# A change to a kernel

A Trainium2 kernel in Tile. Each change is traced through the code before it is run; then its result is given, and at the end why.

## The inputs

From the reference program:

~~~python
kernel_name = 'mk_gnn_preln_d1_gnn_r8_c1a144'
def setup_inputs(seed: int=0):
    np.random.seed(seed)
    _w = jnp.asarray
    def _rec_inputs():
        import jax
        import jax.numpy as jnp
        _gk = jax.random.key(seed)
        x = -0.0005121 + 1.001 * jax.random.normal(jax.random.fold_in(_gk, 1), (12500, 64), jnp.float32)
        _s = jax.random.randint(jax.random.fold_in(_gk, 2), (200000,), 0, 12500, jnp.int32)
        _d = jax.random.randint(jax.random.fold_in(_gk, 3), (200000,), 0, 12500, jnp.int32)
        _loop = jnp.arange(12500, dtype=jnp.int32)
        src = jnp.concatenate([_s, _d, _loop])
        dst = jnp.concatenate([_d, _s, _loop])
        _o = jnp.argsort(dst, stable=True)
        src = src[_o]
        dst = dst[_o]
        edge_attr_32 = -9.77346e-05 + 0.999888 * jax.random.normal(jax.random.fold_in(_gk, 12), (412500, 32), jnp.float32)
        return (x, src, dst, edge_attr_32)
    x, src, dst, edge_attr_32 = _rec_inputs()
    def _L0_gnn_setup():
        import jax, jax.numpy as jnp
        import numpy as np
        N_NODES = 6250
        N_EDGES = 200000
        NODE_DIM = 64
        EDGE_DIM = 32
        UNITS = 64
        def _glorot(key, shape):
            fan_in, fan_out = (shape[0], shape[1])
            lim = jnp.sqrt(6.0 / (fan_in + fan_out))
            return jax.random.uniform(key, shape, jnp.float32, -lim, lim)
        key = jax.random.key(seed)
        ks = jax.random.split(key, 16)
        msg_in = 2 * NODE_DIM + EDGE_DIM
        upd_in = NODE_DIM + UNITS
        return {'node_features': jax.random.normal(ks[0], (N_NODES, NODE_DIM), jnp.float32), 'edge_features': jax.random.normal(ks[1], (N_EDGES, EDGE_DIM), jnp.float32), 'senders': jax.random.randint(ks[2], (N_EDGES,), 0, N_NODES, jnp.int32), 'receivers': jnp.sort(jax.random.randint(ks[3], (N_EDGES,), 0, N_NODES, jnp.int32)), 'W1': _glorot(ks[4], (msg_in, UNITS)), 'b1': jnp.zeros((UNITS,), jnp.float32), 'W2': _glorot(ks[5], (UNITS, UNITS)), 'b2': jnp.zeros((UNITS,), jnp.float32), 'Wa1': _glorot(ks[6], (msg_in, UNITS)), 'ba1': jnp.zeros((UNITS,), jnp.float32), 'Wa2': _glorot(ks[7], (UNITS, 1)), 'ba2': jnp.zeros((1,), jnp.float32), 'Wu1': _glorot(ks[8], (upd_in, UNITS)), 'bu1': jnp.zeros((UNITS,), jnp.float32), 'Wu2': _glorot(ks[9], (UNITS, UNITS)), 'bu2': jnp.zeros((UNITS,), jnp.float32)}
    _L0_gnn_all = _L0_gnn_setup()
    _L0_gnn_in = {k: v for k, v in _L0_gnn_all.items() if k in ('W1', 'b1', 'W2', 'b2', 'Wa1', 'ba1', 'Wa2', 'ba2', 'Wu1', 'bu1', 'Wu2', 'bu2')}
    del _L0_gnn_all
    return {'x': x, 'src': src, 'dst': dst, 'edge_attr_32': edge_attr_32, 'L0_gnn_W1': _L0_gnn_in['W1'], 'L0_gnn_b1': _L0_gnn_in['b1'], 'L0_gnn_W2': _L0_gnn_in['W2'], 'L0_gnn_b2': _L0_gnn_in['b2'], 'L0_gnn_Wa1': _L0_gnn_in['Wa1'], 'L0_gnn_ba1': _L0_gnn_in['ba1'], 'L0_gnn_Wa2': _L0_gnn_in['Wa2'], 'L0_gnn_ba2': _L0_gnn_in['ba2'], 'L0_gnn_Wu1': _L0_gnn_in['Wu1'], 'L0_gnn_bu1': _L0_gnn_in['bu1'], 'L0_gnn_Wu2': _L0_gnn_in['Wu2'], 'L0_gnn_bu2': _L0_gnn_in['bu2']}
~~~

## The kernel

This version passes the check below. Parts that the changes do not touch are left out, as marked.

~~~python
from contextlib import ExitStack
import concourse.bass as bass
import concourse.tile as tile
from concourse import bass_isa, mybir
from concourse._compat import with_exitstack
from concourse.masks import make_identity
F32 = mybir.dt.float32
I32 = mybir.dt.int32
AF = mybir.ActivationFunctionType
ALU = mybir.AluOpType
AX = mybir.AxisListType
ENG = mybir.EngineType
PSUM = bass.MemoryType.PSUM
DRAM = bass.MemoryType.DRAM
P = 128
EP = 128
D = 64
DE = 32
U = 64
C = 2 * U
S1 = U + 1
K = 8
G = 16
R = 32
SHIFT = 8
W = R + SHIFT
WR = 64
H = K // 2
E2 = H * EP
B = 4
ACTS = 6
WINS = 3
NQ = 4
NC = 8
TABLES = 4
RAW = 4
STEP = 24
WARM = 3
ROUND = 12582912.0
WIDE = 128
EPS = 1e-5
NEG = -3.0e38
BIG = 3.0e38
PARTS = [("pair", 4 * C), ("we", C), ("bias", C), ("wu2h", 2 * D), ("wa2", U), ("bu2", D), ("w2b", U), ("wu1a", U), ("wu2", D), ("ba2", 1), ("w_bup", 2 * U), ("bu1", 1)]
HALVED = 3
WHY = "a receiver's number; windows past the last node are padded"
@with_exitstack
def gnn_kernel(ctx: ExitStack, tc: tile.TileContext, n_edges, x, src, dst, dst_row, first, edge,
               weights, out):
    nc = tc.nc
    NB = x.shape[0] // P
    T = src.shape[1]
    NG = T // K
    NP = NB * P
    CB = 14 if NB % 14 == 0 else 2
    full = n_edges // EP
    const = ctx.enter_context(tc.tile_pool(name="const", bufs=1))
    dram = ctx.enter_context(tc.tile_pool(name="dram", bufs=1, space=DRAM))
    ts_d = dram.tile([NP, C], F32, name="ts_d")
    tr_d = dram.tile([NP + WR, C], F32, name="tr_d")
    bu_d = dram.tile([U, NB, P], F32, name="bu_d")
    NT = -(-NB // NC)
    bq_d = dram.tile([NT, P, P // 2 * NC], F32, name="bq_d")
    xb_d = dram.tile([NT, P, NC * D], F32, name="xb_d")
    ident = const.tile([P, P], F32, name="ident")
    make_identity(nc, ident)
    w_all = const.tile([P, sum(n for _, n in PARTS)], F32, name="w_all")
    part, at = {}, 0
# ... lines 69 to 78 left out
    src_full = const.tile([P, T], I32, name="src_sb")
    src_sb = src_full[:EP]
    base_sb = const.tile([1, NG + 1], I32, name="base_sb")
    iota_w = const.tile([P, 2, W], F32, name="iota_w")
    nc.gpsimd.iota(iota_w, pattern=[[-SHIFT, 2], [1, W]], base=0, channel_multiplier=0,
                   allow_small_or_imprecise_dtypes=True)
    iota_p = const.tile([P, 1], F32, name="iota_p")
# ... lines 86 to 88 left out
    real = const.tile([EP, K], F32, name="real")
# ... lines 90 to 92 left out
    unreal = const.tile([EP, K], F32, name="unreal")
    nc.vector.tensor_scalar(unreal, real, 1.0, BIG, op0=ALU.subtract, op1=ALU.mult)
    zero = const.tile([P, P], F32, name="zero")
    nc.vector.memset(zero, 0.0)
    ones = const.tile([P, P], F32, name="ones")
    nc.vector.memset(ones, 1.0)
    starts = list(range(0, NG - 11, B)) + [NG - 11, NG - 9] + list(range(NG - 7, NG))
    NS = len(starts)
    nmax = const.tile([P, NS + 1], F32, name="nmax")
    nc.vector.memset(nmax[:, 0:1], BIG)
    total = const.tile([P, 1], F32, name="total")
    nc.vector.memset(total, 0.0)
    start = const.tile([P, 2], F32, name="start")
    nc.vector.memset(start[:, 0:1], 0.0)
    nc.vector.memset(start[:, 1:2], BIG)
    bases = const.tile([33, NG + 1], I32, name="bases")
    nc.vector.memset(bases[0:1, NG:], 0)
    nc.vector.memset(bases[32:33, NG:], 0)
    acts = [const.tile([EP, K, S1], F32, name=f"acts{i}") for i in range(ACTS)]
    for a in acts:
        nc.vector.memset(a[:, :, U:S1], 1.0)
    wins = [const.tile([P, 2, 2, C], F32, name=f"wins{i}") for i in range(WINS)]
    for w in wins:
        nc.vector.memset(w, 0.0)
    stack = const.tile([2 * D, C], F32, name="stack")
    w2t = const.tile([U, S1], F32, name="w2t")
    w2u = const.tile([S1, 2, U], F32, name="w2u")
    dloc = const.tile([EP, T], F32, name="dloc")
    bj = const.tile([P, NG, 2], F32, name="bj")
    hT = const.tile([2 * D, NB // 2, P], F32, name="hT")
    far = const.tile([EP, 3], F32, name="far")
    wrong = const.tile([EP, 1], I32, name="wrong")
    gather = ctx.enter_context(tc.tile_pool(name="gather", bufs=6))
    with tc.tile_pool(name="node1", bufs=1) as node1, \
            tc.tile_pool(name="node", bufs=2) as node, \
            tc.tile_pool(name="node_ps", bufs=2, space=PSUM) as node_ps:
        x_v = x.rearrange("(p b) d -> p b d", b=NB)
        nc.sync.dma_start(src_full[:, :RAW * K], src[:, :RAW * K])
        raws = [gather.tile([P, K, C], F32, name="gs").rearrange("p k c -> p (k c)").rearrange(
# ... lines 132 to 140 left out
        for c, n in chunks:
            xc = node.tile([P, CB, D], F32, name="xc", bufs=min(len(chunks), 8))[:, :n, :]
# ... lines 143 to 149 left out
        dst_full = node1.tile([P, T], I32, name="dst_sb")
        nc.sync.dma_start(dst_full, dst)
        dst_sb = dst_full[:EP]
        base_full = node1.tile([P, NG], I32, name="base_p")
# ... lines 154 to 156 left out
        pin = tc.keep_in_program_order
        def windows():
# ... lines 159 to 171 left out
            fall = node1.tile([EP, NG - 1], F32, name="fall")
            pin(nc.vector.tensor_tensor(fall, base_p[:, :NG - 1], base_p[:, 1:], ALU.subtract))
            pin(nc.vector.tensor_reduce(far[:, 2:3], fall, AX.X, ALU.max))
        eps = node1.tile([P, 1], F32, name="eps")
        nc.vector.memset(eps, EPS)
        pin(nc.scalar.activation(node1.tile([P, 1], F32, name="spare"), eps, AF.Sqrt))
        xms, sqs, rstds, hs, tss = ({} for _ in range(5))
        def squares(i):
            subtract(i)
            square(i)
        def subtract(i):
            n = chunks[i][1]
            total = node.tile([P, CB], F32, name="total")[:, :n]
            pin(nc.vector.tensor_reduce(total, xcs[i], AX.X, ALU.add))
            xm = xms[i] = xcs[i]
            pin(nc.vector.scalar_tensor_tensor(xm, total[:, :, None].to_broadcast([P, n, D]), -1.0 / D,
                                               xcs[i], op0=ALU.mult, op1=ALU.add))
        def square(i):
            n = chunks[i][1]
            sq = sqs[i] = node.tile([P, CB, D], F32, name="sq", bufs=3)[:, :n, :]
            pin(nc.scalar.activation(sq, xms[i], AF.Square))
        def totals(i):
            n = chunks[i][1]
            rstd = rstds[i] = node.tile([P, CB], F32, name="rstd")[:, :n]
            pin(nc.vector.tensor_reduce(rstd, sqs.pop(i), AX.X, ALU.add))
        def deviation(i):
            pin(nc.scalar.activation(rstds[i], rstds[i], AF.Sqrt, bias=eps, scale=1.0 / D))
        def normal(i):
            n = chunks[i][1]
            rstd = rstds.pop(i)
            pin(nc.vector.reciprocal(rstd, rstd))
            h = hs[i] = node.tile([P, CB, D], F32, name="h")[:, :n, :]
            pin(nc.vector.scalar_tensor_tensor(h, xms.pop(i), 0.0,
                                               rstd[:, :, None].to_broadcast([P, n, D]),
                                               op0=ALU.max, op1=ALU.mult))
        def transpose(i):
            c, nn = chunks[i]
            h = hs.pop(i)
            pts = []
            for b in range(0, nn, 8):
                n = min(8, nn - b)
                pt = node_ps.tile([P, 4, P], F32, name="pt")
                for k in range(n // 2):
                    pin(nc.tensor.transpose(pt[:, k, :], h[:, b + 2 * k:b + 2 * k + 2, :], ident))
                q = (c + b) // 2
                pin(nc.scalar.copy(hT[:, q:q + n // 2, :], pt[:, :n // 2, :]))
        def rows_of(pn, r, c, m):
            for k in range(m // 2):
                for h in range(2):
                    rows = slice(h * D, (h + 1) * D)
                    pin(nc.tensor.matmul(pn[:, h, k, :], hT[rows, c // 2 + k, :],
                                         w_pair[rows, r, h * C:(h + 1) * C], start=True, stop=True))
        def senders(i, first, last):
            c, nn = chunks[i]
            last = min(last, nn)
            if first == 0:
                tss[i] = node.tile([P, CB, C], F32, name="ts")[:, :nn, :]
            ts = tss[i]
            for b in range(first, last, 8):
                m = min(8, last - b)
                pn = node_ps.tile([P, 2, 4, C], F32, name="pn", bufs=3)
# ... lines 233 to 237 left out
        def products():
            w2t_ps = node_ps.tile([P, 4, P], F32, name="pt")[:U, 0, :S1]
            pin(nc.tensor.transpose(w2t_ps, w2b, ident[:S1, :S1]))
            pin(nc.scalar.copy(w2t, w2t_ps))
            w2u_ps = node_ps.tile([P, 4, P], F32, name="pt")[:S1, 0, :U]
            pin(nc.tensor.matmul(w2u_ps, w2t, wu1a, start=True, stop=True))
            pin(nc.scalar.copy(w2u, w2u_ps[:, None, :].to_broadcast([S1, 2, U])))
            for w in wins:
                for r in range(2):
                    rows = slice(WR + r * DE, WR + (r + 1) * DE)
                    pin(nc.scalar.copy(w[rows, :, r, :], we[rows, None, :].to_broadcast([DE, 2, C])))
        RD = 2 * K
        raw_sum, raw_dev = ([node1.tile([P, RD], F32, name=f"{k}{a}") for a in range(RAW // 2)]
# ... lines 251 to 253 left out
        def raw_center(a):
            pin(nc.vector.tensor_reduce(raw_sum[a], flats[a], AX.X, ALU.add))
            pin(nc.vector.scalar_tensor_tensor(flats[a], raw_sum[a][:, :, None].to_broadcast([P, RD, D]), -1.0 / D,
                                               flats[a], op0=ALU.mult, op1=ALU.add))
            sq = raw_sq[a] = node_ps.tile([P, 2, 4, C], F32, name="pn", bufs=3).rearrange(
                "p h k c -> p (h k c)").rearrange("p (r d) -> p r d", d=D)
            pin(nc.scalar.activation(sq, flats[a], AF.Square))
        def raw_total(a):
            pin(nc.vector.tensor_reduce(raw_dev[a], raw_sq.pop(a), AX.X, ALU.add))
            pin(nc.scalar.activation(raw_dev[a], raw_dev[a], AF.Sqrt, bias=eps, scale=1.0 / D))
        def raw_normal(a):
            pin(nc.vector.reciprocal(raw_dev[a], raw_dev[a]))
            pin(nc.vector.scalar_tensor_tensor(flats[a], flats[a], 0.0, raw_dev[a][:, :, None].to_broadcast([P, RD, D]),
                                               op0=ALU.max, op1=ALU.mult))
        def raw_turn(a):
            for r in range(2):
                pt = node_ps.tile([P, 4, P], F32, name="pt")
                for k in range(4):
                    pin(nc.tensor.transpose(pt[:, k, :], raws[a][:, r, 2 * k:2 * k + 2, :], ident))
                pin(nc.scalar.copy(raws[a][:, r, :, :], pt))
# ... lines 274 to 304 left out
        for c, nn in chunks:
            if c in raw_work:
                raw_work[c]()
            tr = node.tile([P, CB, C], F32, name="tr")[:, :nn, :]
            for b in range(0, nn, 8):
                n = min(8, nn - b)
                pn = node_ps.tile([P, 2, 4, C], F32, name="pn", bufs=3)
# ... lines 312 to 323 left out
def tile_bias(tc, c, first, v, work, ps, bus):
    nc = tc.nc
    pin = tc.keep_in_program_order
    m = min(NC, v["NB"] - c)
    if first:
        bus[c] = work.tile([U, P * NC], F32, name="bu", bufs=1)[:, :P * m]
    elif m <= 4:
        return
    i = 0 if first else 4
    n = min(4, m - i)
    pb = ps.tile([P, 4, P], F32, name="mt")[:, :n // 2, :]
    pin(nc.tensor.matmul(pb, v["w_bup"], v["hT"][:, (c + i) // 2:(c + i + n) // 2, :], start=True, stop=True))
    to = bus[c].rearrange("u (h p b) -> u h p b", h=2, b=m)
    for b in range(i, i + n):
        r = b % 2
        if b >= i + 2 and m // 2 > 1:
            continue
        q = 2 if m // 2 > 1 else 1
        rows = slice(r * U, (r + 1) * U)
        pin(nc.vector.tensor_scalar(
            to[:, :, :, b:b + 2 * q - 1:2],
            pb[rows, (b - i) // 2:(b - i) // 2 + q, :].rearrange("u q (h p) -> u h p q", h=2),
            v["bu1"][rows], None, op0=ALU.add))
def tile_bias_out(tc, c, v, bus):
    m = min(NC, v["NB"] - c)
    for h in range(2):
        tc.nc.sync.dma_start(v["bq_d"][c // NC, h * U:(h + 1) * U, :P // 2 * m],
                             bus[c][:, h * P // 2 * m:(h + 1) * P // 2 * m])
def halves(ap, c, n, h, NB):
    return ap.rearrange("(h p b) d -> h p b d", h=2, b=NB)[h, :, c:c + n, :].rearrange("p (k i) d -> p k (i d)", k=2)
def tile_rest(tc, c, step, v, work, rest):
    nc = tc.nc
    n = min(NC, v["NB"] - c)
    if step == 0:
        xt = rest[c] = work.tile([P, 4 * P], F32, name="xt", bufs=1)[:, :n * D]
        for h in range(2):
            nc.sync.dma_start(xt[:, h * n // 2 * D:(h + 1) * n // 2 * D], halves(v["x"], c, n, h, v["NB"]))
    elif step == 1:
        xv = rest[c].rearrange("p (b d) -> p b d", d=D)
        tc.keep_in_program_order(
            nc.vector.tensor_tensor(xv, xv, v["bu2_r"][:, None, :].to_broadcast([P, n, D]), ALU.add))
    else:
        nc.sync.dma_start(v["xb_d"][c // NC, :, :n * D], rest.pop(c))
def one_pass(tc, n_edges, v):
    nc = tc.nc
    NB, T, NG, NP, NT = (v[k] for k in ("NB", "T", "NG", "NP", "NT"))
# ... lines 370 to 374 left out
    wa2, ba2_c, w2b, wu1a, wu2h, we, gather = (
        v[k] for k in ("wa2", "ba2_c", "w2b", "wu1a", "wu2h", "we", "gather"))
    AHEAD = 2
    starts, NS, nmax, total, start, ones, bases, acts, wins, stack, w2u = (
        v[k] for k in ("starts", "NS", "nmax", "total", "start", "ones", "bases", "acts", "wins",
                       "stack", "w2u"))
    batch = [sum(1 for i in starts if i <= g) - 1 for g in range(NG)]
    size = [e - i for i, e in zip(starts, starts[1:] + [NG])]
    pin = tc.keep_in_program_order
    with ExitStack() as ctx:
        keep = ctx.enter_context(tc.tile_pool(name="keep", bufs=1))
        NH = NP // 2
        sums = keep.tile([P, NH + 2 * W], F32, name="sums")
        stand = keep.tile([P, NH + 2 * W], F32, name="stand")
        base_lo, base_hi = bases[0:1], bases[32:33]
        scale = keep.tile([P, NS], F32, name="scale")
        inv = keep.tile([P, 1], F32, name="inv")
        eos = [keep.tile([P, NQ * H * P], F32, name=f"eo{i}") for i in range(2)]
        dbs = keep.tile([P, NQ * H * P], F32, name="dbs")
        hT = v["hT"].rearrange("d b p -> d (b p)")
        with tc.tile_pool(name="work2", bufs=2) as work2, \
                tc.tile_pool(name="small", bufs=3) as small, \
                tc.tile_pool(name="pre_ps", bufs=AHEAD + 1, space=PSUM) as pre_ps, \
                tc.tile_pool(name="one_ps", bufs=1, space=PSUM) as one_ps:
            pes, gss, lgs, ps_, psums, sps, pps, ees, mts, sms = ({} for _ in range(10))
            at_sp, at_lo, at_hi, bus, rest = {}, {}, {}, {}, {}
            tr_w = bass.AP(tensor=tr_d.tensor, offset=tr_d.offset,
                           ap=[[C, NP + WR - SHIFT], [SHIFT * C, 2], [1, C]])
            def registers(g, engine, at, base=base_sb, top=NP - 1):
                n = min(NQ, NG + (base is not base_sb) - g)
                _, regs = nc.values_load_multi_w_load_instructions(
                    base[0:1, g:g + n], engines=[engine], min_val=0, max_val=top,
                    skip_runtime_bounds_check_because=WHY)
                for i in range(n):
                    at[g + i] = regs[i]
            def load(g):
                t = g * K
                if g % NQ == 0:
                    registers(g, ENG.SP, at_sp)
                full = None if g < RAW else gather.tile([P, K, C], F32, name="gs")
                gss[g] = full
                for j in range(0 if g < RAW else K):
                    rows = WIDE if j == 3 else EP
                    nc.gpsimd.indirect_dma_start(
                        out=full[:rows, j, :], out_offset=None, in_=ts_d[:, :],
                        in_offset=bass.IndirectOffsetOnAxis(ap=src_full[:rows, t + j:t + j + 1], axis=0))
                if g % NQ == 0:
                    n = min(NQ, NG - g) * E2
                    eo = eos[g // NQ % 2]
                    i = g // NQ % 2
                    db = dbs[i * WR:(i + 1) * WR].bitcast(I32)
                    for i in range(g, min(g + NQ, NG)):
                        e = slice((i - g) * E2, (i - g + 1) * E2)
                        ees[i] = eo[:, e], db[:, e]
                    nc.sync.dma_start(eo[WR:, :n],
                                      edge[:, g * E2:g * E2 + n])
                    for r in range(2):
                        nc.sync.dma_start(
                            db[r * R:(r + 1) * R, :n],
                            bass.AP(tensor=dst_row.tensor, offset=dst_row[r:r + 1, g * E2:].offset,
                                    ap=[[0, R], [1, n]]))
                eo, db = ees.pop(g)
                win = wins[g % WINS]
                for r in range(2):
                    nc.sync.dma_start(win[r * R:(r + 1) * R, :, r, :],
                                      tr_w[bass.ds(at_sp[g], R), :, :])
                for h in range(2):
                    e = slice(h * E2 // 2, (h + 1) * E2 // 2)
                    pin(nc.vector.tensor_scalar(eo[:WR, e], db[:, e], bj[g // NQ % 2 * WR:(g // NQ % 2 + 1) * WR, g, h:h + 1], None,
                                                op0=ALU.is_equal))
                pe = pes[g] = pre_ps.tile([P, K, C], F32, name="pe")[:EP]
                for q in range(H):
                    pin(nc.tensor.matmul(pe[:, 2 * q:2 * q + 2, :], eo[:, q * EP:(q + 1) * EP],
                                         win[:, q // 2, :, :], start=True,
                                         stop=g >= RAW))
                    if g < RAW:
                        turned = v["raws"][g // 2][:, g % 2].rearrange("p k d -> p (k d)")
                        pin(nc.tensor.matmul(pe[:, 2 * q:2 * q + 2, :], turned[:, q * EP:(q + 1) * EP],
                                             v["w_pair"][:, 0], start=False, stop=True))
            def begin(g):
                gs = gss.pop(g)
                sm = sms[g] = work2.tile([EP, K, C], F32, name="sm", bufs=2)
                if g < RAW:
                    pin(nc.vector.tensor_copy(sm, pes[g]))
                else:
                    pin(nc.vector.tensor_tensor(sm, pes[g], gs, ALU.add))
                pin(nc.scalar.activation(pes[g], sm, AF.Tanh))
            def end(g, then=None):
                s = batch[g]
                if g == starts[s]:
                    lgs[s] = small.tile([EP, B * K], F32, name="lg")
                gs, th = sms.pop(g), pes.pop(g)
                def message():
                    pin(nc.vector.scalar_tensor_tensor(acts[g % ACTS][:, :, 0:U], th[:, :, U:C], 1.0,
                                                       gs[:, :, U:C], op0=ALU.add, op1=ALU.mult))
                if g < NG - 1:
                    message()
                att = th[:, :, 0:U]
                pin(nc.vector.scalar_tensor_tensor(att, th[:, :, 0:U], 1.0, gs[:, :, 0:U],
                                                   op0=ALU.add, op1=ALU.mult))
                pin(nc.vector.tensor_tensor(att, att, wa2[:EP, None, :].to_broadcast([EP, K, U]),
                                            ALU.mult))
                k = (g - starts[s]) * K
                pin(nc.vector.tensor_reduce(lgs[s][:, k:k + K], att, AX.X, ALU.add))
                if then:
                    then()
                if g == starts[s] + size[s] - 1:
                    mts[s] = top(s)
                if g == NG - 1:
                    message()
            def top(s):
                n = size[s] * K
                lg = lgs[s]
                pin(nc.vector.tensor_tensor(lg[:, :n], lg[:, :n], ba2_c[:EP].to_broadcast([EP, n]), ALU.add))
                if s == NS - 1:
                    pin(nc.vector.tensor_tensor(lg[:, n - K:n], lg[:, n - K:n], real, ALU.mult))
                    pin(nc.vector.tensor_tensor(lg[:, n - K:n], lg[:, n - K:n], unreal, ALU.add))
                mx = small.tile([EP, 1], F32, name="mx")
                pin(nc.vector.tensor_reduce(mx, lg[:, :n], AX.X, ALU.max))
                mt = one_ps.tile([P, 4, P], F32, name="mt")[:, 0, :EP]
                pin(nc.tensor.transpose(mt, mx.to_broadcast([EP, P]), ident[:EP, :EP]))
                return mt
            def weigh(s):
                n = size[s] * K
                gm = small.tile([P, 1], F32, name="gm")
                pin(nc.vector.tensor_reduce(gm, mts.pop(s), AX.X, ALU.max, negate=True))
                pin(nc.vector.tensor_tensor(nmax[:, s + 1:s + 2], gm, nmax[:, s:s + 1], ALU.min))
                fall = small.tile([P, 1], F32, name="fall")
                pin(nc.vector.tensor_tensor(fall, nmax[:, s + 1:s + 2], nmax[:, s:s + 1], ALU.subtract))
                pin(nc.scalar.activation(scale[:, s:s + 1], fall, AF.Exp))
                p = ps_[s] = small.tile([EP, B * K], F32, name="p")
                psum = small.tile([EP, 1], F32, name="psum")
                pin(nc.scalar.activation(p[:, :n], lgs.pop(s)[:, :n], AF.Exp, bias=nmax[:EP, s + 1:s + 2],
                                         accum_out=psum))
                psums[s] = psum
            bank = one_ps.tile([P, 4, P], F32, name="sp").rearrange("p k c -> p (k c)")
# ... lines 511 to 513 left out
            def by_node(g):
                k = (g - starts[batch[g]]) * K
                wt = work2.tile([EP, K, W], F32, name="wt")
                p = ps_[batch[g]]
                pin(nc.vector.tensor_tensor(
                    same.rearrange("p (r h) w -> p r h w", r=2), iota_ps[:, :, None, :].to_broadcast([EP, 2, H, W]),
                    dloc[:, g * K:(g + 1) * K].rearrange("p (r h) -> p r h", r=2)[:, :, :, None].to_broadcast(
                        [EP, 2, H, W]), ALU.is_equal))
                pin(nc.vector.tensor_tensor(wt, same, p[:, k:k + K, None].to_broadcast([EP, K, W]), ALU.mult))
                sp = sps[g] = bank[:S1, :W]
                for j in range(K):
                    pin(nc.tensor.matmul(sp, acts[g % ACTS][:, j, :], wt[:, j, :],
                                         start=j == 0, stop=j == K - 1))
            def out_of(g):
                sp = sps[g]
                ss = sps[g] = work2.tile([S1, W], F32, name="ss")
                pin(nc.vector.tensor_copy(ss, sp))
            def project(g):
                pp = pps[g] = one_ps.tile([P, 4, P], F32, name="mt")[:, 0, :W]
                pin(nc.tensor.matmul(pp, w2u.rearrange("s h u -> s (h u)"), sps.pop(g),
                                     start=True, stop=True))
            def put(g, part=None):
                if g % NQ == 0 and g not in at_lo:
                    registers(g, ENG.DVE, at_lo, base_lo, NH + W)
                    registers(g, ENG.DVE, at_hi, base_hi, NH + W)
                s = batch[g]
                for h, at in enumerate((at_lo, at_hi)):
                    rows, cols = slice(h * U, (h + 1) * U), bass.ds(at[g], W)
                    if part != "stand":
                        pp = pps[g]
                        if g == starts[s]:
                            pin(nc.vector.scalar_tensor_tensor(sums[rows, cols], sums[rows, cols],
                                                               scale[rows, s:s + 1], pp[rows],
                                                               op0=ALU.mult, op1=ALU.add))
                        else:
                            pin(nc.vector.tensor_tensor(sums[rows, cols], sums[rows, cols], pp[rows],
                                                        ALU.add))
                    if part != "sums":
                        pin(nc.vector.tensor_copy(stand[rows, cols],
                                                  nmax[rows, s + 1:s + 2].to_broadcast([U, W])))
            assert NB % 2 == 0 and NT <= 13
            bs, xs, spare = {}, {}, {}
            def width(t):
                return min(NC, NB - t * NC)
            def inputs(t):
                n = P // 2 * NC
                if t < 8:
                    i = (t // 4 + (NG - 1) // NQ + 1) % 2
                    bs[t], xs[t] = eos[i][:, t % 4 * n:(t % 4 + 1) * n], hT[:, t * n:(t + 1) * n]
                else:
                    gs = gather.tile([P, K, C], F32, name="gs").rearrange("p k c -> p (k c)")
                    bs[t], xs[t] = gs[:, :n], gs[:, n:]
                m = width(t)
                bs[t], xs[t] = bs[t][:, :P // 2 * m], xs[t][:, :m * D]
                nc.sync.dma_start(bs[t], bq_d[t, :, :P // 2 * m])
                nc.sync.dma_start(xs[t], xb_d[t, :, :m * D])
            at, weighed = [None, None], [0]
            def weigh_upto(s):
                while weighed[0] <= s:
                    weigh(weighed[0])
                    weighed[0] += 1
            def totals(s):
                pin(nc.vector.scalar_tensor_tensor(total[:EP], total[:EP], scale[:EP, s:s + 1], psums.pop(s),
                                                   op0=ALU.mult, op1=ALU.add))
            def sum_up(g):
                one, two = at
                if one is not None:
                    out_of(one)
                yield
                if two is not None:
                    put(two)
                yield
                if one is not None:
                    project(one)
                if g is not None:
                    s = batch[g]
                    weigh_upto(s)
                    if g == starts[s]:
                        totals(s)
                    by_node(g)
                at[:] = g, one
                yield
            for g in range(AHEAD):
                load(g)
            done = 0
            for g in range(NG):
                more = None
                if done <= g - B - 1 or g >= NG - 14 and done < g - 3 or g >= NG - 8 and done < g - 2 or \
                        g >= NG - 6 and done < g - 1 or g >= NG - 4 and done < g:
                    more, done = sum_up(done), done + 1
                if more and g == NG - 1:
                    next(more)
                begin(g)
                if more and g < NG - 1:
                    next(more)
                if g < 4:
# ... lines 610 to 619 left out
                if 0 <= t < NT and r in (1, 5):
                    tile_bias(tc, t * NC, r == 1, v, work2, one_ps, bus)
# ... lines 622 to 625 left out
                end(g)
                if batch[g] and g == starts[batch[g]]:
                    weigh_upto(batch[g] - 1)
                if g in (NG - 15, NG - 9, NG - 7, NG - 5):
                    for _ in sum_up(done):
                        pass
                    done += 1
                    if g == starts[batch[g]] + size[batch[g]] - 1:
                        weigh_upto(batch[g])
                for t in {NG - 5: [0, 1], NG - 4: [2, 3], NG - 2: range(4, NT)}.get(g, []):
                    inputs(t)
                if g == min(30, NG):
                    pin(nc.vector.tensor_reduce(far[:, 0:1], dloc, AX.X, ALU.max))
                    pin(nc.vector.tensor_scalar(far[:, 0:1], far[:, 0:1], -float(R - 1), None,
                                                op0=ALU.add))
                if g == min(40, NG):
                    pin(nc.vector.tensor_reduce(far[:, 1:2], dloc, AX.X, ALU.min, negate=True))
                if g == min(46, NG):
                    worst = small.tile([EP, 1], F32, name="worst", bufs=1)
                    pin(nc.vector.tensor_reduce(worst, far, AX.X, ALU.max))
                    worst_ps = one_ps.tile([P, 4, P], F32, name="mt")[:EP, 0, :EP]
                    pin(nc.tensor.transpose(worst_ps, worst.to_broadcast([EP, EP]), ident[:EP, :EP]))
                if g == min(47, NG):
                    pin(nc.vector.tensor_reduce(worst, worst_ps, AX.X, ALU.max))
                    pin(nc.vector.tensor_scalar(wrong, worst, 0.0, None, op0=ALU.is_gt))
                if 0 <= t < NT:
                    if r == 7:
                        tile_bias_out(tc, t * NC, v, bus)
                    elif r in (0, 3, 6):
                        tile_rest(tc, t * NC, r // 3, v, work2, rest)
            tc.mark_branch_hint_location("again", "LikelyTaken",
                                         engines=[ENG.SP, ENG.DVE, ENG.PE, ENG.Activation])
            def factors():
                fac = stand[:, W:W + NH]
                pin(nc.scalar.activation(fac, fac, AF.Exp, bias=last, scale=-1.0))
            two, one = at[1], at[0]
            end(NG - 1, then=lambda: put(two))
            out_of(one)
            weigh_upto(NS - 1)
            totals(NS - 1)
            project(one)
# ... lines 667 to 672 left out
            free = [work2.tile([P, K, C], F32, name="sm", bufs=2).rearrange("p k c -> p (k c)") for _ in range(2)]
            free.append(hT[:, 8 * P // 2 * NC:8 * P // 2 * NC + K * C])
            uts, outs = ([f[:, i * P // 2 * NC:(i + 1) * P // 2 * NC] for f in free] for i in range(2))
            free_ps = [pre_ps.tile([P, K, C], F32, name="pe").rearrange("p k c -> p (k c)") for _ in range(3)]
            sv, fv = (t[:, W:W + NH].rearrange("f (p b) -> f p b", b=NB) for t in (sums, stand))
            pos = {}
            def first(t):
                n = width(t)
                ut, at = uts[t % 3][:, :P // 2 * n], slice(t * NC, t * NC + n)
                pin(nc.vector.scalar_tensor_tensor(ut.rearrange("u (p b) -> u p b", b=n), sv[:, :, at], inv,
                                                   fv[:, :, at], op0=ALU.mult, op1=ALU.mult))
                pin(nc.gpsimd.tensor_tensor(ut, ut, bs.pop(t), ALU.add))
            def silu(t):
                ut = uts[t % 3][:, :P // 2 * width(t)]
                pin(nc.scalar.activation(ut, ut, AF.Silu))
            def second(t):
                n = width(t) // 2
                uv = uts[t % 3][:, :P * n].rearrange("u (m i) -> u i m", i=n)
                po = pos[t] = free_ps[t % 3][:, :H * 2 * D].rearrange("p (i h d) -> p i h d", h=2, d=D)[:, :n]
                for i in range(n):
                    pin(nc.tensor.matmul(po[:, i, :, :], uv[:, i], wu2h, start=True, stop=True))
            def rest(t):
                n = width(t)
                res = outs[t % 3][:, :n * D]
                rv, xv = (a.rearrange("p (h i d) -> p i h d", h=2, d=D) for a in (res, xs.pop(t)))
                pin(nc.vector.tensor_tensor(rv, pos.pop(t), xv, ALU.add))
                for h in range(2):
                    nc.sync.dma_start(halves(v["out"], t * NC, n, h, NB), res[:, h * n // 2 * D:(h + 1) * n // 2 * D])
            all_ps = one_ps.tile([P, 4, P], F32, name="mt")[:, 0, :]
            pin(nc.tensor.matmul(all_ps[:, 0:1], ones, total, start=True, stop=True))
# ... lines 703 to 707 left out
            put(NG - 1, "sums")
            for t in range(NT + 2):
                if t < NT:
                    first(t)
                if 1 <= t <= NT:
                    silu(t - 1)
                    second(t - 1)
# ... lines 715 to 718 left out
def general(tc, n_edges, v, dst):
    nc = tc.nc
    NB, T, NG, NP, CB, full = (v[k] for k in ("NB", "T", "NG", "NP", "CB", "full"))
# ... lines 722 to 725 left out
    with ExitStack() as ctx:
        keep = ctx.enter_context(tc.tile_pool(name="keep_g", bufs=1))
        act_d = dram.tile([EP, T, S1], F32, name="act_d")
        sum_d = [dram.tile([NP + P, S1], F32, name=f"sum_d{r}") for r in range(TABLES)]
        before = keep.tile([EP, EP], F32, name="before")
        nc.vector.memset(before, 1.0)
        nc.gpsimd.affine_select(before, before, pattern=[[-1, EP]], compare_op=ALU.is_gt, fill=0.0,
                                base=0, channel_multiplier=1)
        spare = keep.tile([EP, 1], F32, name="spare")
        nc.gpsimd.iota(spare, pattern=[[0, 1]], base=NP, channel_multiplier=1,
                       allow_small_or_imprecise_dtypes=True)
        dst_sb = keep.tile([EP, T], I32, name="dst_g")
        nc.sync.dma_start(dst_sb, dst)
        dstf = keep.tile([EP, T], F32, name="dstf")
        nc.vector.tensor_copy(dstf, dst_sb)
        logit = keep.tile([EP, T], F32, name="logit")
        zero = keep.tile([P, 9 * S1], F32, name="zero_g")
# ... lines 743 to 749 left out
        with tc.tile_pool(name="bu_g", bufs=2) as work:
            for t in range(v["NT"]):
                m = min(NC, NB - t * NC)
                raw = work.tile([U, 2, P // 2 * NC], F32, name="raw_g")
                for h in range(2):
                    nc.sync.dma_start(raw[:, h, :P // 2 * m], v["bq_d"][t, h * U:(h + 1) * U, :P // 2 * m])
                bu = work.tile([U, NC, P], F32, name="bu_g")[:, :m, :]
# ... lines 757 to 760 left out
        with tc.tile_pool(name="gather_g", bufs=2) as gather, \
                tc.tile_pool(name="edge_g", bufs=2) as work, \
                tc.tile_pool(name="edge_g_ps", bufs=2, space=PSUM) as edge_ps:
            for g in range(0, T, G):
                ng = min(G, T - g)
                et = work.tile([DE, 2, G // 2 * EP], F32, name="et")
# ... lines 767 to 769 left out
                act = work.tile([EP, G, S1], F32, name="act")
                nc.vector.memset(act[:, :, U:S1], 1.0)
                for k in range(0, ng, K):
                    gs = gather.tile([EP, K, C], F32, name="gs_g")
                    gd = gather.tile([EP, K, C], F32, name="gd_g")
# ... lines 775 to 780 left out
                    pe = edge_ps.tile([P, K, C], F32, name="pe_g")[:EP]
# ... lines 782 to 788 left out
                    att = work.tile([EP, K, U], F32, name="att_g")
# ... lines 790 to 798 left out
        top = keep.tile([P, 1], F32, name="top")
        nc.vector.memset(top, NEG)
        nc.vector.tensor_reduce(top[:EP], logit, AX.X, ALU.max)
        top_all = keep.tile([P, 1], F32, name="top_all")
# ... lines 803 to 805 left out
        total = keep.tile([P, 1], F32, name="total_g")
        nc.vector.memset(total, 0.0)
        nc.vector.tensor_reduce(total[:EP], logit, AX.X, ALU.add)
        inv = keep.tile([P, 1], F32, name="inv_g")
        nc.gpsimd.partition_all_reduce(inv, total, P, bass_isa.ReduceOp.add)
        nc.vector.reciprocal(inv, inv)
        with tc.tile_pool(name="sums_g", bufs=2) as work, \
                tc.tile_pool(name="sums_g_ps", bufs=2, space=PSUM) as sums_ps:
            for g in range(0, T, G):
                ng = min(G, T - g)
                act = work.tile([EP, G, S1], F32, name="act")
                nc.sync.dma_start(act[:, :ng, :], act_d[:, g:g + ng, :])
                for k in range(0, ng, K):
                    t = g + k
                    mine = dstf[:, t:t + K]
                    row = sums_ps.tile([P, K, P], F32, name="row")[:EP, :, :EP]
# ... lines 822 to 824 left out
                    same = work.tile([EP, K, EP], F32, name="same")
                    nc.vector.tensor_tensor(same, row, mine[:, :, None].to_broadcast([EP, K, EP]), ALU.is_equal)
                    weight = work.tile([EP, K, EP], F32, name="weight")
# ... lines 828 to 830 left out
                    later = work.tile([EP, K], F32, name="later")
                    nc.vector.tensor_reduce(later, same, AX.X, ALU.max)
                    away = work.tile([EP, K], F32, name="away")
                    nc.vector.tensor_scalar(away, mine, -1.0, spare, op0=ALU.mult, op1=ALU.add)
                    nc.vector.tensor_tensor(away, away, later, ALU.mult)
                    to = work.tile([EP, K], I32, name="to")
                    nc.vector.tensor_tensor(to, away, mine, ALU.add)
                    ps = sums_ps.tile([P, K, P], F32, name="ps_g")[:EP]
# ... lines 839 to 841 left out
                    sm = work.tile([EP, K, S1], F32, name="sm")
# ... lines 843 to 851 left out
        with tc.tile_pool(name="upd_g", bufs=2) as work, \
                tc.tile_pool(name="upd_g_ps", bufs=2, space=PSUM) as upd_ps:
            for c in range(0, NB, CB):
                part = work.tile([P, TABLES, CB, S1], F32, name="part")
# ... lines 856 to 859 left out
                xc = work.tile([P, CB, D], F32, name="xc_g")
                nc.sync.dma_start(xc, x_v[:, c:c + CB, :])
                res = work.tile([P, CB, D], F32, name="res_g")
                for b in range(0, CB, 4):
                    n = min(4, CB - b)
                    pa = upd_ps.tile([S1, 4, P], F32, name="pa")
                    for i in range(n):
                        nc.tensor.transpose(pa[:, i, :], part[:, 0, b + i, :], ident)
                    sT = work.tile([S1, 4, P], F32, name="sT")
                    nc.vector.tensor_copy(sT[:, :n, :], pa[:, :n, :])
                    pg = upd_ps.tile([U, 4, P], F32, name="pg")
                    nc.tensor.matmul(pg[:, :n, :], w2b, sT[:, :n, :], start=True, stop=True)
                    aT = work.tile([U, 4, P], F32, name="aT")
                    nc.vector.tensor_scalar(aT[:, :n, :], pg[:, :n, :], inv[:U], None, op0=ALU.mult)
                    pu = upd_ps.tile([U, 4, P], F32, name="pu_g")
                    nc.tensor.matmul(pu[:, :n, :], wu1a, aT[:, :n, :], start=True, stop=True)
                    uT = work.tile([U, 4, P], F32, name="uT_g")
                    bb = work.tile([U, 4, P], F32, name="bb_g")
# ... lines 878 to 880 left out
                    po = upd_ps.tile([P, 4, D], F32, name="po_g")
# ... lines 882 to 887 left out
_WEIGHTS = ["W1", "b1", "W2", "b2", "Wa1", "ba1", "Wa2", "ba2", "Wu1", "bu1", "Wu2", "bu2"]
def _laid_out(w):
    import numpy as np
    first = np.concatenate([w["Wa1"], w["W1"]], axis=1)
    part = {k: np.zeros((P, n), np.float32) for k, n in PARTS}
    for r in range(2):
        for h in range(2):
            at = (2 * r + h) * C
            part["pair"][h * D:(h + 1) * D, at:at + C] = first[r * D:(r + 1) * D]
    for r in (0, 64, 96):
        part["we"][r:r + DE] = first[2 * D:]
    part["bias"][:] = np.concatenate([w["ba1"], w["b1"]])
    for h in range(2):
        part["wu2h"][h * U:(h + 1) * U, h * D:(h + 1) * D] = w["Wu2"]
    part["wa2"][:] = w["Wa2"].reshape(-1)
    part["bu2"][:] = w["bu2"]
    part["ba2"][:] = w["ba2"]
    for r in range(2):
        part["w_bup"][r * D:(r + 1) * D, r * U:(r + 1) * U] = w["Wu1"][:D]
    part["bu1"][:, 0] = np.tile(w["bu1"], 2)
    part["w2b"][:S1] = np.concatenate([w["W2"], w["b2"][None]])
    part["wu1a"][:U] = w["Wu1"][D:]
    part["wu2"][:U] = w["Wu2"]
    return np.concatenate([part[k] for k, _ in PARTS], axis=1)
def kernel(x, src, dst, edge_attr_32, **weights):
    import numpy as np
    import concourse.bacc as bacc
    from concourse.bass_utils import run_bass_kernel_spmd
    x, src, dst, edge = (np.asarray(a) for a in (x, src, dst, edge_attr_32))
# ... lines 917 to 919 left out
    def padded(a, rows, mode="constant"):
        return np.pad(a, [(0, rows - a.shape[0])] + [(0, 0)] * (a.ndim - 1), mode=mode)
# ... lines 922 to 933 left out
    nc = bacc.Bacc("TRN2", target_bir_lowering=False, num_devices=1)
    args = [nc.dram_tensor(k, v.shape, mybir.dt.from_np(v.dtype), kind="ExternalInput").ap()
            for k, v in arrays.items()]
    out = nc.dram_tensor("out_0_dram", (nb * P, D), F32, kind="ExternalOutput").ap()
# ... lines 938 to 942 left out
~~~

## The check

Each version is built for the chip and then run in the instruction-level simulator with its race detector on. The run must end, and the outputs must be finite and agree with the reference within bounds. A version can fail by a data race, a semaphore race, a deadlock, NaN or inf, wrong values, a read of memory that it has not written, or a refusal by the build. The simulator fills memory that was never written with NaN and refuses most reads of bytes that still belong to an earlier tile. Tile gives a tile its slot at its first write; tiles of one tag take their slots in the order in which the code first writes them, while other ready work may be reordered; a deadlock over slots is found when the kernel is built. The race detector takes semaphore waits and drains, with what follows from them, as order. Queue order serves between TensorE's matmuls and transposes, except in the row-tile case below; on another engine it does not order a compute instruction's write after an earlier compute instruction's read, whatever the distance. It also counts as data races, when nothing orders them, two engines on one PSUM bank and 32-partition quadrant, reads included; two matmuls from different row tiles of one tiling mode into one bank and quadrant; and two Pool instructions in which different Q7 cores both read or both write the same 16 partitions, the cores being counted from each operand's start partition. A wait on an engine's compute instruction covers its earlier compute instructions. Most reads of SBUF or PSUM bytes last written under another tensor's name are refused, padding included.

## Change 1, to the kernel above

~~~diff
--- before.py
+++ after.py
@@ -37,6 +37,7 @@
 STEP = 24
 WARM = 3
 ROUND = 12582912.0
+RING = 8192
 WIDE = 128
 EPS = 1e-5
 NEG = -3.0e38
@@ -397,6 +398,7 @@
                 tc.tile_pool(name="pre_ps", bufs=AHEAD + 1, space=PSUM) as pre_ps, \
                 tc.tile_pool(name="one_ps", bufs=1, space=PSUM) as one_ps:
             pes, gss, lgs, ps_, psums, sps, pps, ees, mts, sms = ({} for _ in range(10))
+            ths = {}
             at_sp, at_lo, at_hi, bus, rest = {}, {}, {}, {}, {}
             tr_w = bass.AP(tensor=tr_d.tensor, offset=tr_d.offset,
                            ap=[[C, NP + WR - SHIFT], [SHIFT * C, 2], [1, C]])
@@ -453,17 +455,19 @@
                                              v["w_pair"][:, 0], start=False, stop=True))
             def begin(g):
                 gs = gss.pop(g)
-                sm = sms[g] = work2.tile([EP, K, C], F32, name="sm", bufs=2)
+                sm = sms[g] = work2.tile([EP, K, C], F32, name="sm", bufs=3)
                 if g < RAW:
                     pin(nc.vector.tensor_copy(sm, pes[g]))
                 else:
                     pin(nc.vector.tensor_tensor(sm, pes[g], gs, ALU.add))
-                pin(nc.scalar.activation(pes[g], sm, AF.Tanh))
+                th = ths[g] = work2.tile([EP, K, C], F32, name="th", bufs=2)
+                pin(nc.scalar.activation(th, sm, AF.Tanh))
             def end(g, then=None):
                 s = batch[g]
                 if g == starts[s]:
                     lgs[s] = small.tile([EP, B * K], F32, name="lg")
-                gs, th = sms.pop(g), pes.pop(g)
+                gs, th = sms.pop(g), ths.pop(g)
+                pes.pop(g)
                 def message():
                     pin(nc.vector.scalar_tensor_tensor(acts[g % ACTS][:, :, 0:U], th[:, :, U:C], 1.0,
                                                        gs[:, :, U:C], op0=ALU.add, op1=ALU.mult))
@@ -567,6 +571,7 @@
                 bs[t], xs[t] = bs[t][:, :P // 2 * m], xs[t][:, :m * D]
                 nc.sync.dma_start(bs[t], bq_d[t, :, :P // 2 * m])
                 nc.sync.dma_start(xs[t], xb_d[t, :, :m * D])
+            LAST = NG - 15
             at, weighed = [None, None], [0]
             def weigh_upto(s):
                 while weighed[0] <= s:
@@ -598,7 +603,7 @@
             done = 0
             for g in range(NG):
                 more = None
-                if done <= g - B - 1 or g >= NG - 14 and done < g - 3 or g >= NG - 8 and done < g - 2 or \
+                if done <= g - B - 2 or g >= NG - 14 and done < g - 3 or g >= NG - 8 and done < g - 2 or \
                         g >= NG - 6 and done < g - 1 or g >= NG - 4 and done < g:
                     more, done = sum_up(done), done + 1
                 if more and g == NG - 1:
@@ -617,19 +622,21 @@
                 if g + AHEAD < NG:
                     load(g + AHEAD)
                 t, r = divmod(g - 16, STEP)
-                if 0 <= t < NT and r in (1, 5):
-                    tile_bias(tc, t * NC, r == 1, v, work2, one_ps, bus)
+                if 0 <= t < NT and r in (2, 6):
+                    tile_bias(tc, t * NC, r == 2, v, work2, one_ps, bus)
                 if more:
                     next(more)
                 if g == NG - 1:
                     break
-                end(g)
-                if batch[g] and g == starts[batch[g]]:
-                    weigh_upto(batch[g] - 1)
+                for e in ([g - 1] if 0 < g < LAST else []) + ([g - 1, g] if g == LAST else []) + ([g] if g > LAST else []):
+                    end(e)
+                    if batch[e] and e == starts[batch[e]]:
+                        weigh_upto(batch[e] - 1)
                 if g in (NG - 15, NG - 9, NG - 7, NG - 5):
-                    for _ in sum_up(done):
-                        pass
-                    done += 1
+                    for _ in range(2 if g == NG - 15 else 1):
+                        for _ in sum_up(done):
+                            pass
+                        done += 1
                     if g == starts[batch[g]] + size[batch[g]] - 1:
                         weigh_upto(batch[g])
                 for t in {NG - 5: [0, 1], NG - 4: [2, 3], NG - 2: range(4, NT)}.get(g, []):
@@ -670,7 +677,7 @@
             factors()
             by_node(NG - 1)
             put(one, "sums")
-            free = [work2.tile([P, K, C], F32, name="sm", bufs=2).rearrange("p k c -> p (k c)") for _ in range(2)]
+            free = [work2.tile([P, K, C], F32, name="sm", bufs=3).rearrange("p k c -> p (k c)") for _ in range(2)]
             free.append(hT[:, 8 * P // 2 * NC:8 * P // 2 * NC + K * C])
             uts, outs = ([f[:, i * P // 2 * NC:(i + 1) * P // 2 * NC] for f in free] for i in range(2))
             free_ps = [pre_ps.tile([P, K, C], F32, name="pe").rearrange("p k c -> p (k c)") for _ in range(3)]
@@ -931,7 +938,8 @@
     }
     arrays["weights"] = _laid_out({w: np.asarray(weights[f"L0_gnn_{w}"]) for w in _WEIGHTS})
     arrays = {f"in_{k}_dram": v for k, v in arrays.items()}
-    nc = bacc.Bacc("TRN2", target_bir_lowering=False, num_devices=1)
+    nc = bacc.Bacc("TRN2", target_bir_lowering=False, num_devices=1,
+                   dynamic_dma_scratch_size=RING)
     args = [nc.dram_tensor(k, v.shape, mybir.dt.from_np(v.dtype), kind="ExternalInput").ap()
             for k, v in arrays.items()]
     out = nc.dram_tensor("out_0_dram", (nb * P, D), F32, kind="ExternalOutput").ap()
~~~

### Trace

1. The hunks in order.
 - `RING = 8192` is a new constant.
 - `ths = {}` is a new dict.
 - `begin`: `sm` goes from 2 to 3 slots. A new SBUF tag `th` [128,8,128] F32 with 2 slots takes the Tanh output, which used to go back into PSUM `pes[g]`.
 - `end`: `th` comes from `ths`, and `pes` is only popped.
 - `LAST = NG - 15`.
 - Lag: `done <= g - B - 1` becomes `g - B - 2`.
 - Loop: `tile_bias` moves from r 1, 5 to r 2, 6. `end` runs one trip late below LAST, twice at LAST, and on time after it. Two extra `sum_up` calls run at NG-15.
 - `free` asks for tag `sm` with 3 slots.
 - `Bacc` gets `dynamic_dma_scratch_size=RING`.

2. Sizes. 412500/128 gives 3223 columns, rounded to a multiple of K = 3224, so NG = 403. The mask `real` covers only the last K columns, which agrees. NB = 98, NT = 13. `starts` = 0,4,…,388, 392, 394, 396,…,402, so NS = 107. LAST = 388.

3. SBUF space, bytes per partition.
 - const: `w_all` 5408, `src_sb` 12896, `dloc` 12896, `hT` 25088, `acts` 12480, `wins` 6144, `bj` 3232, the two base rows 3264, the rest about 3840. Sum about 85248.
 - gather: 24576, giving 109824.
 - keep: `sums` and `stand` 50816, `scale` and `inv` 480, `eos` 16384, `dbs` 8192, giving 185696.
 - work2: `sm` 12288, `th` 8192, `bu` 4096, `xt` 2048, `wt` 2560, `ss` 320, giving 215200.
 - small: 1184, giving 216384.
 
 The active size is 229376 by the Trainium skill's SBUF page. Less 8192 of ring, about 221000 remain, so the printed tiles fit with about 4600 to spare. With 16384 reserved they would not fit, which explains the ring change. Left-out const lines could add small tiles; none of that is guessed at.

4. Operands. Tanh now goes SBUF to SBUF. `message` and `att` read `th` and `gs` in SBUF, both starting at partition 0, so no two inputs start in different quadrants. `th` is wholly written by the activation before `end` reads it. Legal.

5. Are the new slots enough? `sm[g]` and `th[g]` are born in `begin(g)`, and below LAST they are last read in `end(g)` on trip g+1. At `begin(g)` the live ones are g-1 and g. Two `th` slots and three `sm` slots hold that. PSUM `pe` is now free right after the add, so `pre_ps` has more slack than before.

6. Ring `acts`, 6 slots. On trip g, `by_node(g-6)` is written before `end(g-1)`. `end(g-1)` overwrites the slot of g-7, consumed on trip g-1. At trip 388, `end(387)` takes the slot of 381 (used on trip 387) and `end(388)` takes the slot of 382, used by `by_node(382)` just above. No overwrite of live data.

7. Weights in time? Batch s ends at 4s+3. `end(4s+3)` runs on trip 4s+4, `end(4s+4)` with `weigh(s)` on trip 4s+5, and `by_node(4s)` on trip 4s+6. The order holds.

8. PSUM tag `mt` in `one_ps` has bufs=1, and `top`, `project`, `tile_bias` and `worst_ps` share it. Steady trips: `top(s)` is asked for at the end of trip 4s+4, after that trip's `project`. The transpose needs that pp's slot, which `put` on trip 4s+5 releases. `put` sits before `end(4s+4)` and hence before `weigh(s)`, so DVE reaches it. The next `project` then waits for `weigh(s)`, and nothing on DVE before `weigh(s)` needs PE work queued behind that project. No cycle.

9. `tile_bias`: r = 2 or 6 means g = 18+24t or 22+24t, both 2 mod 4. `mts` is outstanding over the middle of trips that are 1 mod 4, so the old r of 1, 5 would have clashed and the new one does not. At g = 46, `pb` is written and read before `project`, and `worst_ps` comes after. Its read on trip 47 comes after `end(46)`, which has no `top`. Closed.

10. Trip 388 by hand. Before it, done = 382 and `at` = [381, 380]. The condition 382 <= 403-15-6 = 382 holds, so `sum_up(382)` runs: `out_of(381)`, `put(380)`, `project(381)`, `by_node(382)`. Now `at` = [382, 381], and pp[381] occupies the single `mt` slot. Its only reader is `put(381)`, in the second part of the next `sum_up`.

11. The new loop on that trip then runs `[g - 1, g]`, that is `end(387)` and `end(388)`. 387 is the last of batch 96 (384..387), so `mts[s] = top(s)` asks for `mt` and issues the transpose. Its slot is free only once `put(381)` has read pp. Next `end(388)`, with 388 == starts[97], calls `weigh_upto(96)`. `weighed[0]` is 96, since `sum_up(382)` had only needed batch 95. So `weigh(96)` emits `pin(nc.vector.tensor_reduce(gm, mts.pop(s), ...))`. Only after that do the two extra `sum_up` calls start, and the first, `sum_up(383)`, holds `put(381)`.

12. Could DVE do `put(381)` first? Both the reduce in `weigh` and the add in `put` go through `pin = tc.keep_in_program_order` on the vector engine, so the reduce stays ahead. The chain is: transpose(96) waits for the slot of pp[381]; that waits for `put(381)`; that stands behind `weigh(96)`; that waits for transpose(96). The ring is closed, with no second `mt` slot to break it.

13. Did the kernel before have this ring? There `top(96)` came on trip 387 and `put` at the start of trip 388, ahead of `weigh(96)`. On trip 396, where a batch both starts and ends, `weigh_upto(batch[g])` stands after the extra `sum_up`. The doubled `end` removes the `put` that used to lie between `top(96)` and `weigh(96)`.

14. Rest of the tail: the two extra calls bring done to 385, the old figure, and later trips are as before. The smaller DMA ring remains a lesser doubt; the Trainium skill does not say how many descriptors 8192 must hold here.

15. Weighing: the slot cycle at g = 388 depends only on written order, so it holds on every schedule and would be met while the kernel is built. No numeric or race fault was found ahead of it. The forecast is a deadlock over the `mt` slot.

Verdict before the run: it deadlocks (chance of passing: 5 in 100).

### Result

The version deadlocked.

~~~text
DeadlockException: Deadlock detected!
Tile gs_29412 (needed by I-29415, InstDMACopy from kernel.py::420) is waiting for a slot of tag 'gs' (without tag= or offset=, a tile's tag is its name) of pool 'gather' (bufs=6); all of that tag's slots are held by gs_28924, gs_29003, gs_29122, gs_29210, gs_29274, gs_29340.
Tile mt_29057 (needed by I-29058, InstMatmult from kernel.py::499) is waiting for a slot of tag 'mt' (without tag= or offset=, a tile's tag is its name) of pool 'one_ps' (bufs=1); all of that tag's slots are held by mt_29037.
If the tiles on a line above must be live at the same time, raise bufs= for their tag or give some of them another tag.
  line 946, in kernel: with tile.TileContext(nc) as tc:
~~~

## Trying a fix

Steps 10 to 12 found this. `mt_29037` is the product from `project(381)`, and `mt_29057` is `top(96)`'s transpose output, waiting behind it. `gs_29412` starves because later `begin` calls are stuck on DVE. A repair must place `put(381)` between `end(387)` and `weigh(96)`.

~~~diff
--- before.py
+++ after.py
@@ -630,12 +630,15 @@
                     break
                 for e in ([g - 1] if 0 < g < LAST else []) + ([g - 1, g] if g == LAST else []) + ([g] if g > LAST else []):
+                    if e == LAST:
+                        for _ in sum_up(done):
+                            pass
+                        done += 1
                     end(e)
                     if batch[e] and e == starts[batch[e]]:
                         weigh_upto(batch[e] - 1)
                 if g in (NG - 15, NG - 9, NG - 7, NG - 5):
-                    for _ in range(2 if g == NG - 15 else 1):
-                        for _ in sum_up(done):
-                            pass
-                        done += 1
+                    for _ in sum_up(done):
+                        pass
+                    done += 1
                     if g == starts[batch[g]] + size[batch[g]] - 1:
                         weigh_upto(batch[g])
~~~

`put(381)` now frees `mt` before `weigh(96)`. `project(382)` waits for that weighing, but `by_node(383)`'s vector work and `end(388)` need nothing behind it. Batch 95 is already weighed, and slots 381 and 382 of `acts` are consumed before reuse. `sum_up(384)` follows, so `done` still reaches 385 and later trips keep their order. No tile is added. Untested tail trips and the 8192-byte ring remain the main risks. Chance of passing: 84 in 100.

The patched version passed the check.

The run confirms that the slot cycle is gone and that the check accepts the tail; the patched version was not run on a chip. The patch cures the fault for the check and keeps the change whole, giving up only back-to-back `end(387)` and `end(388)`. "A repair must place" is too strict: `put(381)` alone could precede `end(387)`, with `project(382)` left after it, or `weigh_upto(96)` could follow the extra `sum_up(383)`. Moving the whole of `sum_up(383)` ahead of `end(387)` would not do: the transpose of `top(96)` would then wait for `put(382)`, which is written after `weigh(96)`.

## Why change 1 failed

The deciding rule is that a tile of a tag with one slot waits for the last reader of the tile before it, and that reader must not be pinned behind a reader of the waiting tile. It comes from `bufs=1` on `one_ps` together with `keep_in_program_order`.

On a chip. The build stops while the instructions are being ordered, so no program exists and nothing reaches a chip.

The trace in hindsight. Steps 10 to 12 decided it. Steps 8 and 10 rest partly on left-out lines: only two `next(more)` calls per ordinary trip are printed for the three parts of `sum_up`, so the third is presumed. The space sum of step 3 leaves out unseen const lines. The first result did not settle step 14's doubt about the smaller DMA ring. The patched version keeps `RING`, so the check accepts it; that says nothing of its descriptor need on hardware.

To carry over. When a software pipeline's delay is flushed by running two stages in one trip, list each request for a single-slot tag between them and check that the previous holder's reader is written before the pinned instruction that reads the new tile.
